# A change to a kernel

A Trainium2 kernel in raw Bass. Each change is traced through the code before it is run; then its result is given, and at the end why.

## The inputs

From the reference program:

~~~python
kernel_name = 'mk_xattn_ffn_d2_seqx_r8_96eee0'
~~~

The reference program's inputs, by name, type and shape:

~~~text
x: float32 [8, 256, 128]
ctx_1024: float32 [8, 256, 128]
itok_BxS_8_8191: int32 [8, 256]
itok_BxS2_1_8191: int32 [8, 256]
mask_BxSxS2_if1: int32 [8, 256, 256]
L0_xattn_wq_w: float32 [128, 128]
L0_xattn_wq_b: float32 [128]
L0_xattn_wk_w: float32 [128, 128]
L0_xattn_wk_b: float32 [128]
L0_xattn_wv_w: float32 [128, 128]
L0_xattn_wv_b: float32 [128]
L0_xattn_wo_w: float32 [128, 128]
L0_xattn_wo_b: float32 [128]
L0_ffn_Wg: float32 [128, 8]
L0_ffn_bg: float32 [8]
L0_ffn_W1: float32 [8, 128, 512]
L0_ffn_b1: float32 [8, 512]
L0_ffn_W2: float32 [8, 512, 128]
L0_ffn_b2: float32 [8, 128]
L1_xattn_W_q: float32 [128, 128]
L1_xattn_W_k: float32 [128, 128]
L1_xattn_W_v: float32 [128, 128]
L1_xattn_W_o: float32 [128, 128]
L1_ffn_W_fc: float32 [512, 128]
L1_ffn_W_proj: float32 [128, 512]
~~~

## The kernel

This version passes the check below. Parts that the changes do not touch are left out, as marked.

~~~python
from contextlib import ExitStack
import numpy as np
import concourse.bass as bass
from concourse import mybir
F32 = mybir.dt.float32
F16 = mybir.dt.float16
BF16 = mybir.dt.bfloat16
I32 = mybir.dt.int32
U32 = mybir.dt.uint32
ALU = mybir.AluOpType
ACT = mybir.ActivationFunctionType
AX = mybir.AxisListType
P = 128
B, S, D, H = 8, 256, 128, 16
DH = D // H
QT = S // P
NT = B * QT
HG = 4
NG = H // HG
NE, HID = 8, 512
# ... lines 21 to 24 left out
W_CHUNK = W_BLOCKS // B
# ... lines 26 to 36 left out
def constants():
    eye = np.eye(P, dtype=np.float32)
    before = np.triu(np.ones((P, P), np.float32), 1)
# ... lines 40 to 45 left out
    slope_col = np.tile(slopes.astype(np.float32), B)[:, None]
# ... lines 47 to 55 left out
def layer(index, sem):
    names = ["ctx_loaded", "norm_own", "xvar", "xrstd", "xn_ready", "xnT_done", "xnT_copied",
             "q_done", "q_copied", "k_done", "k_copied", "v_done", "v_copied", "q_hi", "q_lo",
# ... lines 59 to 61 left out
    ly = {n: sem(f"L{index}_{n}") for n in names}
    ly.update(index=index, bias=index == 0, position=index == 1)
    if ly["position"]:
# ... lines 65 to 69 left out
def build(nc, t, out):
    with ExitStack() as ctx:
        def sb(name, shape, dt=F32):
            return ctx.enter_context(nc.sbuf_tensor(name, shape, dt))
        def psum(name, shape, dt=F32):
# ... lines 75 to 81 stand in the diff
        W = {}
        for L in range(2):
            for n in "qkvo":
                W[n, L] = sb(f"w{n}{L}", [P, D])
        qkb = sb("qkb", [P, 3])
        qkbs = sb("qkbs", [P, 2])
        vb = sb("vb", [P, D])
        ob = sb("ob", [P, D])
        ctxT = [sb(f"ctxT{i}", [P, S]) for i in range(2)]
        xn = [sb(f"xn{i}", [P, QT, D]) for i in range(2)]
# ... lines 92 to 100 left out
        qf, kf = sb("qf", [P, S]), sb("kf", [P, S])
        q_hi = [sb(f"q_hi{i}", [P, S], F16) for i in range(2)]
        q_lo = [sb(f"q_lo{i}", [P, S], F16) for i in range(2)]
# ... lines 104 to 112 left out
        Pt = [sb(f"Pt{i}", [P, HG, QT * S]) for i in range(NG)]
# ... lines 114 to 116 left out
        attn = sb("attn", [P, QT, D])
# ... lines 118 to 131 left out
        mask_least = sb("mask_least", [P, 1])
        mask_hit = sb("mask_hit", [P, 1])
        mask_any = sb("mask_any", [P, 1], I32)
        mk = {n: sem(f"mask_{n}") for n in ("raw", "bias", "own", "count", "any")}
        layers = ly = [layer(0, sem), layer(1, sem)]
        loaded, loaded_x, loaded_late, pos_stored = sem("loaded"), sem("loaded_x"), sem("loaded_late"), sem("pos_stored")
# ... lines 138 to 144 stand in the diff
        b1c = sb("b1c", [P, HC, NE])
        braw = sb("braw", [P, NE * D // P])
        brest = sb("brest", [P, NE * D // P])
        bparts = sb("bparts", [P, PARTS, NE * D // P], F16)
        b2rows = sb("b2rows", [P, NE * D], F16)
        ones16 = sb("ones16", [P, P], F16)
        wg = sb("wg", [P, NE])
        bg = sb("bg", [P, NE])
        xn2 = Pt[2][:, :, :].rearrange("p i (t d) -> p (i t) d", d=D)
        before = sb("before", [P, P])
# ... lines 155 to 158 left out
        onehot = sb("onehot", [P, NT, NE])
# ... lines 160 to 162 left out
        gate = sb("gate", [P, NT])
# ... lines 164 to 184 left out
        xn_dram = nc.dram_tensor("normed_x", (NT * P, D), F32).ap()
        ys_dram = nc.dram_tensor("sorted_y", (SLOT_TILES * P, D), F32).ap()
        gT = [sb(f"gT{i}", [P, S]) for i in range(2)]
        st_all = sb("st_all", [P, NT, 6])
        mv_all = sb("mv_all", [P, NT, 2])
        ve_all = sb("ve_all", [P, NT])
        rstd_all = sb("rstd_all", [P, NT])
        xt = [sb(f"xt{i}", [P, D]) for i in range(XT_BUFS)]
        x_t = [sb(f"x_t{i}", [P, P]) for i in range(X_BUFS)]
# ... lines 194 to 204 stand in the diff
        wpr = sb("wpr", [P, HC, D])
        hr, h2 = ([Pt[n][:, 2 * i:2 * i + 2, :].rearrange("p a (k n) -> p (a k) n", k=QT) for i in range(2)]
                  for n in range(2))
        mem = [Pt[2 + i][:, :, :].rearrange("p i (k n) -> p (i k) n", n=S) for i in range(2)]
        spike = [sb(f"spike{i}", [P, STEPS, S], F16) for i in range(2)]
# ... lines 210 to 212 left out
        fin = [sb(f"fin{i}", [P, QT, D]) for i in range(2)]
        ff = {n: sem(f"ff_{n}") for n in ("norm_own", "var", "rstd", "xn", "xT", "xTc", "h", "relu", "sq", "y",
                                          "yc", "mem", "above", "spike", "count", "out", "stored0", "stored1")}
        block = ctx.enter_context(nc.Block())
        def slots_loop(eng, slot_fn):
            for s in range(-3, B + 1):
# ... lines 219 to 221 left out
        def exists(s, d):
            return s is None or 0 <= s + d < B
        def attention_on_tensor(pe, ly, masked, ffn=None):
# ... lines 225 to 241 left out
            def scores(b, i, nxt, cur):
                for hh in range(2):
                    h = 2 * i + hh
                    if nxt:
                        if h == 0:
                            pe.wait_ge(ly["q_tile"], 64 * (b + 2))
                            pe.wait_ge(ly["k_rep"], 48 * (b + 2))
                            if ly["position"]:
# ... lines 250 to 252 left out
                    if cur and hh == 0:
# ... lines 254 to 257 left out
                    for n in range(QT):
                        if nxt:
                            first = p1(b + 1, h, n)
                        if cur:
# ... lines 262 to 264 left out
                if cur:
                    second.then_inc(ly["p2_done"], 1)
            def pv(b, par, g):
# ... lines 268 to 270 left out
                for k in range(QT):
                    for i in range(HG):
                        mm = pe.matmul(M[O_BANK[g]][32 * i:32 * i + 32, 0:S], Vt[par][:, k, HG * g + i, :],
                                       Pt[g][:, i, k * S:(k + 1) * S], start=(k == 0), stop=(k == QT - 1))
# ... lines 275 to 281 left out
            def slot_fn(b, par, s):
                new, nxt, cur, old, older = (exists(s, d) for d in (2, 1, 0, -1, -2))
                par1 = 1 - par
                if s == -1 and ly["bias"]:
                    pe.wait_ge(loaded_x, 16 * N_LOADS_X)
                    pe.matmul(M[1][:, 0:D], vb[:, :], W["o", 0][:, :], start=True, stop=True).then_inc(ly["vb_turned"], 1)
                def pair(i):
                    scores(b, i, nxt, cur)
# ... lines 290 to 299 left out
                gate = s == B and ly["bias"]
                pair(0)
                if ffn and s == B:
                    pe.wait_ge(ly["exp_done"], 8 * B - 1)
# ... lines 304 to 307 left out
                if cur:
# ... lines 309 to 315 left out
                if new:
                    pe.wait_ge(ly["xn_ready"], b + 3)
                    if cur:
                        pe.wait_ge(ly["mT_copied"], 2 * b + 2)
                    elif nxt:
# ... lines 321 to 323 left out
                    for q in range(QT):
                        mm = pe.transpose(M[0][:, q * P:(q + 1) * P], xn[par][:, q, :], eye[:, :])
                    mm.then_inc(ly["xnT_done"], 1)
                if gate:
# ... lines 328 to 336 left out
                if gate:
# ... lines 338 to 397 left out
        def keys_on_scalar(act, ly, b, nxt):
# ... lines 399 to 407 left out
            if b == -2:
                act.wait_ge(ly["k_hi"], 1)
                if ly["bias"]:
                    act.wait_ge(inited, INIT_TILES)
                for block in (0, 2):
                    act.dma_start(Kt[0][block:P:4, :, :], k_hi[:, :]).then_inc(ly["k_rep"], 16)
        def attention_on_scalar(act, ly, ffn=None):
            def o_copy(b, par, g):
                act.wait_ge(ly["pv_done"], 4 * b + g + 1)
                act.activation(Osb[par][:, g, :], M[O_BANK[g]][:, 0:S], ACT.Identity,
                               bias=rows[:, 2:3] if ly["position"] else 0.0).then_inc(ly["o_copied"], 1)
            def slot_fn(b, par, s):
                new, nxt, cur, old, older = (exists(s, d) for d in (2, 1, 0, -1, -2))
                def exp(i):
# ... lines 422 to 435 left out
                exp(0)
                if old:
                    o_copy(b - 1, 1 - par, 3)
                if ffn and s == B:
                    ffn_start(ffn, -2)
                if cur:
                    m_copy(b, 1)
                exp(1)
# ... lines 444 to 448 left out
                exp(2)
                if new:
                    act.wait_ge(ly["q_done"], b + 3)
                    if nxt:
                        act.wait_ge(ly["q_lo"], b + 2)
                    act.activation(qf[:, :], M[0][:, 0:S], ACT.Identity, bias=qkbs[:, 0:1] if ly["bias"] else 0.0,
                                   scale=QK / float(np.sqrt(DH))).then_inc(ly["q_copied"], 1)
                    act.wait_ge(ly["q_copied"], b + 3)
                    if cur:
                        act.wait_ge(ly["q_tile"], 64 * (b + 1))
                    act.activation(q_hi[par][:, :], qf[:, :], ACT.Copy).then_inc(ly["q_hi"], 1)
                    if s == -2:
                        act.wait_ge(ly["q_hi"], 1)
                        for block in range(2):
                            act.dma_start(Qt[0][block:P:4, :, :], q_hi[par][:, :]).then_inc(ly["q_tile"], 16)
                exp(3)
                gate = s == B and ly["bias"]
                if gate:
# ... lines 467 to 472 left out
                if gate:
# ... lines 474 to 476 left out
                if nxt and ly["bias"]:
                    m_copy(b + 1, 0)
                exp(4)
                if ffn and s == B - 1:
                    ffn_start(ffn, -3)
                if nxt and ly["position"]:
                    m_copy(b + 1, 0)
                if cur:
# ... lines 485 to 487 left out
                exp(5)
                exp(6)
                if cur:
                    o_copy(b, par, 1)
                exp(7)
                if cur:
# ... lines 494 to 497 left out
        def norm_stats(v, b, own, var, applied=None):
            norm_sums(v, b, own)
            norm_moments(v, b, own, var, applied)
        def norm_sums(v, b, own):
            for q in range(QT):
                i = v.bn_stats(st6[:, q, :], X[:, b * QT + q, :])
            i.then_inc(own, 1)
        def norm_moments(v, b, own, var, applied):
            v.wait_ge(own, 2 * b + 1)
            carrier_on_vector(v)
            if applied:
                v.wait_ge(*applied)
            for q in range(QT):
                i = v.bn_aggr(mv[:, q, :], st6[:, q, :])
            i.then_inc(own, 1)
            v.wait_ge(own, 2 * b + 2)
            v.tensor_scalar(ve[:, :], mv[:, :, 1], EPS, None, ALU.add).then_inc(var, 1)
        def norm_apply(v, b, dst, rst, done):
            v.wait_ge(rst, b + 1)
            for q in range(QT):
                i = v.tensor_scalar(dst[:, q, :], X[:, b * QT + q, :], mv[:, q, 0:1], rstd[:, q:q + 1],
                                    ALU.subtract, ALU.mult)
            i.then_inc(done, 1)
        def norm_apply_on_gpsimd(pool, ly, b, nxt, par):
            pool.wait_ge(ly["xrstd"], b + 1)
            if nxt:
                pool.wait_ge(ly["xnT_done"], b - 1)
            for q in range(QT):
                i = pool.tensor_scalar(xn[par][:, q, :], X[:, b * QT + q, :], mv[:, q, 0:1], rstd[:, q:q + 1],
                                       ALU.subtract, ALU.mult)
            i.then_inc(ly["xn_ready"], 1)
        def norm_root(pool, b, var, rst):
            pool.wait_ge(var, b + 1)
            pool.tensor_tensor(rstd[:, :], ve[:, :], mhalf[:, 0:QT], ALU.pow).then_inc(rst, 1)
        def first_tiles_on_vector(v):
            v.tensor_scalar(Kt[0][:, :, :], Kt[0][:, :, :], rows[:, 0:1], None, ALU.add).then_inc(inited, 1)
            v.tensor_scalar(q_const[:, :, :], q_const[:, :, :], rows[0:KB, 1:2], None, ALU.add).then_inc(inited, 1)
        def other_tiles_on_vector(v):
            v.tensor_copy(eye16[:, :], eye[:, :]).then_inc(inited, 1)
            v.tensor_copy(eye_bf[:, :], eye[:, :]).then_inc(inited, 1)
            for i in range(1, NBUF):
                v.memset(Kt[i][:, :, :], 0.0).then_inc(inited, 1)
            v.memset(Vt[1][:, :, :, :], 0.0).then_inc(inited, 1)
            v.wait_ge(inited, INIT_SECOND)
            v.memset(Vt[1][:, :, :, DH], 1.0).then_inc(inited, 1)
            for i in range(1, NBUF):
                v.tensor_scalar(Kt[i][:, :, :], Kt[i][:, :, :], rows[:, 0:1], None, ALU.add).then_inc(inited, 1)
        def attention_on_vector(v, ly, ffn=None):
            def reduce(b, par, h):
# ... lines 547 to 549 left out
                v.tensor_reduce(nm[par][:, h // 8, :, h % HG, h // HG % 2], S1[h % 2][:, :, :], AX.X, ALU.max, negate=True)\
                 .then_inc(ly["max_done"], 1)
            def shift(b, par, half):
# ... lines 553 to 555 left out
                v.tensor_scalar(mparts[par][:, half, :, :, 0, :].rearrange("p q i g -> p (q i) g"),
                                nm[par][:, half, :, :, :].rearrange("p q i g -> p (q i) g"), 1.0 / MROW, None, ALU.mult) \
                 .then_inc(ly["m_parts"], 1)
            def o_norm(b, q):
# ... lines 560 to 564 left out
                    v.wait_ge(ly["aT_done"], b)
                v.tensor_tensor(attn[:, q, :].rearrange("p (h d) -> p h d", d=DH), ot[:, :, 0:DH],
                                rc[:, q, :].unsqueeze(2).to_broadcast([P, H, DH]), ALU.mult).then_inc(ly["ot_norm"], 1)
            def applied(b):
                if b:
                    return ly["xn_ready"], b
# ... lines 571 to 577 stand in the diff
                        reduce(b + 1, 1 - par, 2 * i + 1)
                if cur and ly["bias"]:
                    shift(b, par, 1)
# ... lines 581 to 593 stand in the diff
                if s == -1 and ly["bias"]:
                    v.wait_ge(ly["vb_turned"], 1)
                    v.tensor_tensor(ob[:, :], ob[:, :], M[1][:, 0:D], ALU.add).then_inc(ly["ob_made"], 1)
                r(1)
                if s == B and ly["bias"]:
                    v.wait_ge(ly["pv_done"], NG * B - 1)
# ... lines 600 to 603 left out
                if s == -2 and ly["bias"]:
                    other_tiles_on_vector(v)
                if old:
                    o_norm(b - 1, 1)
                r(3)
                if nxt and ly["bias"]:
                    shift(b + 1, 1 - par, 0)
# ... lines 611 to 620 stand in the diff
                    gate_stats(v, 0, GATE_AHEAD * QT)
                    gate_variances(v, 0, GATE_AHEAD * QT)
                r(5)
                if nxt:
                    v.wait_ge(ly["v_done"], b + 2)
                    if old:
# ... lines 627 to 629 left out
                if ffn and s == B - 1:
                    ffn_start(ffn, -2)
                r(6)
                if old:
                    v.wait_ge(ly["op_done"], b)
                    if ly["bias"]:
                        v.wait_ge(ly["x_biased"], b)
                    x = X[:, (b - 1) * QT:b * QT, :].rearrange("p q d -> p (q d)")
                    v.tensor_tensor(x, M[1][:, 0:S], x, ALU.add).then_inc(ly["x_added"], 1)
                r(7)
            slots_loop(v, slot_fn)
        def key_rests_on_gpsimd(pool, ly, b, nxt):
# ... lines 642 to 644 left out
            pool.tensor_tensor(k_lo[:, :], kf[:, :], k_hi[:, :], ALU.subtract).then_inc(ly["k_lo"], 1)
        def attention_on_gpsimd(pool, ly):
            def parts(b, par, half):
# ... lines 648 to 654 left out
                pool.tensor_scalar(rest, own, 1.0 / MROW, 0.0, ALU.mult, ALU.add).then_inc(ly["own"], 1)
                pool.wait_ge(ly["own"], base + 1)
                pool.tensor_copy(part[0], rest).then_inc(ly["own"], 1)
                pool.wait_ge(ly["own"], base + 2)
                pool.tensor_tensor(rest, rest, part[0], ALU.subtract).then_inc(ly["own"], 1)
                pool.wait_ge(ly["own"], base + 3)
                pool.tensor_copy(part[1], rest).then_inc(ly["own"], 1)
                pool.wait_ge(ly["own"], base + 4)
# ... lines 663 to 693 stand in the diff
                    pool.wait_ge(ly["ob_made"], 1)
                    pool.tensor_tensor(X[:, (b + 1) * QT:(b + 2) * QT, :], X[:, (b + 1) * QT:(b + 2) * QT, :],
# ... lines 696 to 701 stand in the diff
                    biases_on_gpsimd(pool)
                if s == 4 and ly["bias"]:
                    positions_on_gpsimd(pool)
            slots_loop(pool, slot_and_small_parts)
        def load_weights(sp, n):
            sp.dma_start(w_ff[:, W_CHUNK * n:W_CHUNK * n + W_CHUNK, :], t["w"][:, W_CHUNK * n:W_CHUNK * n + W_CHUNK, :]) \
# ... lines 708 to 710 left out
        def keys_on_sync(sp, ly, b, nxt):
# ... lines 712 to 722 left out
            if ly["position"]:
# ... lines 724 to 729 left out
        def attention_on_sync(sp, ly, late):
# ... lines 731 to 735 left out
            def slot_fn(b, par, s):
                new, nxt, cur = (exists(s, d) for d in (2, 1, 0))
                if new and cur:
                    sp.wait_ge(ly["v_done"], b + 1)
                    sp.wait_ge(ly["k_done"], b + 1)
                if s == -1 and ly["bias"]:
                    sp.wait_ge(inited, N_INIT)
                if new and not keys_ahead(ly, s):
                    context_on_sync(sp, ly, b, par)
                if cur:
                    rows_of_maximum(b, 1)
                    if ly["bias"]:
                        load_weights(sp, b)
                if new:
# ... lines 750 to 755 left out
                    if s > -2:
                        sp.wait_ge(ly["q_hi"], b + 3)
                        for block in range(2):
                            sp.dma_start(tile[block:P:4, :, :], q_hi[par][:, :]).then_inc(ly["q_tile"], 16)
                    sp.wait_ge(ly["q_lo"], b + 3)
                    sp.dma_start(tile[2:P:4, :, :], q_lo[par][:, :]).then_inc(ly["q_tile"], 16)
                    if not keys_ahead(ly, s):
                        keys_on_sync(sp, ly, b, nxt)
                if nxt:
                    rows_of_maximum(b + 1, 0)
                if s in (-1, 0, 1):
                    for dst, src in late[s + 1::3]:
# ... lines 768 to 773 stand in the diff
                ii = v.bn_stats(st_all[:, i, :], X[:, i, :])
            ii.then_inc(moe["norm_own"], 1)
        def gate_variances(v, start, end):
            n = 2 if start else 0
            v.wait_ge(moe["norm_own"], n + 1)
            for i in range(start, end):
                ii = v.bn_aggr(mv_all[:, i, :], st_all[:, i, :])
            ii.then_inc(moe["norm_own"], 1)
            v.wait_ge(moe["norm_own"], n + 2)
            v.tensor_scalar(ve_all[:, start:end], mv_all[:, start:end, 1], EPS, None, ALU.add).then_inc(moe["var"], 1)
        def gate_norms(v, start, end):
            v.wait_ge(moe["rstd"], 2 if start else 1)
            for b in range(start, end):
                for i in range(b * QT, b * QT + QT):
                    ii = v.tensor_scalar(xn2[:, i, :], X[:, i, :], mv_all[:, i, 0:1], rstd_all[:, i:i + 1],
                                         ALU.subtract, ALU.mult)
                ii.then_inc(moe["xn"], 1)
        def gate_on_vector(v):
            gate_stats(v, GATE_AHEAD * QT, NT)
            gate_variances(v, GATE_AHEAD * QT, NT)
            gate_norms(v, GATE_AHEAD, B)
            v.wait_ge(loaded_late, 16 * N_LATE)
            v.wait_ge(moe["gm"], B)
            v.tensor_tensor(logit[:, :, :], S1[0][:, 0, 0:NT * NE].rearrange("p (t e) -> p t e", e=NE),
                            bg[:, :].unsqueeze(1).to_broadcast([P, NT, NE]), ALU.add).then_inc(moe["logit"], 1)
# ... lines 799 to 804 left out
        def gate_products(pe, start, end):
            if start == 0:
                pe.wait_ge(loaded_late, 16 * N_LATE)
                pe.wait_ge(ly[0]["max_done"], H * B)
            for b in range(start, end):
                if b < B:
                    pe.wait_ge(moe["xn"], b + 1)
# ... lines 812 to 824 left out
        def gate_on_tensor(pe):
            gate_products(pe, GATE_AHEAD, B + 1)
            pe.wait_ge(moe["onehot"], 1)
            oh = onehot[:, :, :].rearrange("p t e -> p (t e)")
            pe.matmul(M[0][:, 0:P], before[:, :], oh, start=True, stop=True).then_inc(moe["ranks"], 1)
            pe.matmul(M[1][:, 0:P], ones32[:, :], oh, start=True, stop=True).then_inc(moe["ranks"], 1)
# ... lines 831 to 836 left out
        def gate_copies(act, start, end):
            for b in range(start, end):
# ... lines 839 to 843 left out
        def gate_on_scalar(act):
            gate_copies(act, GATE_AHEAD, B)
            act.wait_ge(moe["r"], 5)
            act.activation(t2[:, :, :].rearrange("p t e -> p (t e)"), t1[:, :, :].rearrange("p t e -> p (t e)"),
                           ACT.Exp).then_inc(moe["exp"], 1)
        def route_on_vector(v):
# ... lines 850 to 857 left out
            step(v.tensor_reduce(top[:, :], logit[:, :, :], AX.X, ALU.max))
            step(v.tensor_tensor(t1[:, :, :], logit[:, :, :], top[:, :].unsqueeze(2).to_broadcast(te), ALU.is_equal))
            step(v.tensor_tensor(t2[:, :, :], t1[:, :, :], num, ALU.mult))
            step(v.tensor_reduce(first[:, :], t2[:, :, :], AX.X, ALU.min))
            v.tensor_tensor(onehot[:, :, :], num, first[:, :].unsqueeze(2).to_broadcast(te), ALU.is_equal).then_inc(moe["onehot"], 1)
            step(v.tensor_tensor(t1[:, :, :], logit[:, :, :], top[:, :].unsqueeze(2).to_broadcast(te), ALU.subtract))
            v.wait_ge(moe["ranks"], 2)
            step(v.tensor_copy(tot[:, :, :], M[1][:, 0:P].rearrange("p (t e) -> p e t", e=NE)))
            step(v.tensor_tensor_scan(cum[:, :, :].rearrange("p e t -> p (e t)"), route_c[:, 1, :],
                                      tot[:, :, :].rearrange("p e t -> p (e t)"), 0.0, ALU.mult, ALU.add))
            step(v.tensor_scalar(cnt_i[:, :], cum[:, :, NT - 1], float(P - 1), None, ALU.add))
            step(v.tensor_scalar(cnt_s[:, :], cnt_i[:, :], 7, None, ALU.arith_shift_right))
            step(v.tensor_copy(ntile[:, :], cnt_s[:, :]))
            step(v.tensor_tensor_scan(tend[:, :], ones32[:, 0:NE], ntile[:, :], 0.0, ALU.mult, ALU.add))
            step(v.tensor_tensor(tstart[:, :], tend[:, :], ntile[:, :], ALU.subtract))
            step(v.tensor_tensor(rbase[:, :, :], cum[:, :, :], tot[:, :, :], ALU.subtract))
            step(v.scalar_tensor_tensor(rbase[:, :, :], tstart[:, :].unsqueeze(2).to_broadcast([P, NE, NT]), float(P),
                                        rbase[:, :, :], ALU.mult, ALU.add))
            step(v.tensor_tensor(cum[:, :, :], M[0][:, 0:P].rearrange("p (t e) -> p e t", e=NE), rbase[:, :, :], ALU.add))
            step(v.tensor_tensor(cum[:, :, :], cum[:, :, :], onehot[:, :, :].rearrange("p t e -> p e t"), ALU.mult))
            step(v.tensor_reduce(slotf[:, :], cum[:, :, :].rearrange("p e t -> p t e"), AX.X, ALU.add))
            v.tensor_copy(slot[:, :], slotf[:, :]).then_inc(moe["slots"], 1)
            v.wait_ge(moe["slots"], 1)
            step(v.tensor_scalar(tile_i[:, :], slot[:, :], 7, None, ALU.arith_shift_right))
            step(v.tensor_copy(tile_of[:, :], tile_i[:, :]))
            step(v.scalar_tensor_tensor(within[:, :], tile_of[:, :], -float(P), slotf[:, :], ALU.mult, ALU.add))
            ij = [P, NT, SLOT_TILES]
            step(v.tensor_tensor(is_tile_of[:, :, :], tile_of[:, :].unsqueeze(2).to_broadcast(ij),
                                 route_c[:, 2, 0:SLOT_TILES].unsqueeze(1).to_broadcast(ij), ALU.is_equal))
            v.tensor_tensor(token_at[:, :, :], is_tile_of[:, :, :], route_c[:, 3, 0:NT].unsqueeze(2).to_broadcast(ij),
                            ALU.mult).then_inc(moe["tokens_known"], 1)
# ... lines 889 to 895 left out
            step(v.tensor_tensor(cmp[:, :, :], tend[:, :].unsqueeze(1).to_broadcast(je),
                                 route_c[:, 2, 0:SLOT_TILES].unsqueeze(2).to_broadcast(je), ALU.is_le))
            step(v.tensor_reduce(expf[:, :], cmp[:, :, :], AX.X, ALU.add))
            v.tensor_scalar(expert[:, :], expf[:, :], float(NE - 1), None, ALU.min).then_inc(moe["slots"], 1)
            v.wait_ge(moe["exp"], 1)
            step(v.tensor_reduce(gsum[:, :], t2[:, :, :], AX.X, ALU.add))
            v.reciprocal(gate[:, :], gsum[:, :]).then_inc(moe["gate"], 1)
        def biases_on_gpsimd(pool):
            pool.wait_ge(loaded_late, 16 * N_LATE)
            pool.memset(b2rows[:, :], 0.0).then_inc(moe["bsplit"], 1)
            pool.tensor_scalar(brest[:, :], braw[:, :], WS, 0.0, ALU.mult, ALU.add).then_inc(moe["bsplit"], 1)
# ... lines 907 to 909 left out
            pool.tensor_tensor(brest[:, :], brest[:, :], bparts[:, 0, :], ALU.subtract).then_inc(parts_made, 1)
# ... lines 911 to 913 left out
            pool.tensor_tensor(bparts[:, 2, :], brest[:, :], bparts[:, 1, :], ALU.subtract).then_inc(moe["bsplit"], 1)
        def positions_on_gpsimd(pool):
            pool.tensor_copy(pos_f[:, :], pos_i[:, :]).then_inc(parts_made, 1)
            pool.wait_ge(parts_made, 3)
            pool.tensor_scalar(pos_r[:, :], pos_f[:, :], slope[:, 0:1], SC / MROW, ALU.mult, ALU.mult).then_inc(parts_made, 1)
# ... lines 919 to 921 left out
            pool.tensor_tensor(pos_r[:, :], pos_r[:, :], pos_parts[:, PARTS, :], ALU.subtract).then_inc(parts_made, 1)
# ... lines 923 to 925 left out
            pool.tensor_tensor(pos_parts[:, PARTS + 2, :], pos_r[:, :], pos_parts[:, PARTS + 1, :], ALU.subtract).then_inc(parts_made, 1)
        def mask_raw(n):
            return Pt[n][:, :, :].rearrange("p i n -> p (i n)").bitcast(I32)
# ... lines 929 to 934 left out
        def mask_on_vector(v, i):
            if i:
                v.wait_ge(mk["bias"], i)
                v.tensor_reduce(mask_min[:, i - 1:i], mask_bias[:, i - 1, :], AX.X, ALU.min).then_inc(mk["own"], 1)
            if i % 2 == 0:
                v.wait_ge(mk["raw"], 16 * (i // 2 + 1))
            v.tensor_scalar(mask_bias[:, i, :], mask_raw(i // 8)[:, i % 8 * S:i % 8 * S + S], 0.0, MASKED,
                            ALU.is_equal, ALU.mult).then_inc(mk["bias"], 1)
        def mask_count_on_vector(v):
            v.wait_ge(mk["bias"], NT)
            v.tensor_reduce(mask_min[:, NT - 1:NT], mask_bias[:, NT - 1, :], AX.X, ALU.min).then_inc(mk["own"], 1)
            v.wait_ge(mk["own"], NT)
            v.tensor_reduce(mask_least[:, :], mask_min[:, :], AX.X, ALU.min).then_inc(mk["own"], 1)
# ... lines 948 to 951 left out
        def mask_on_tensor(pe):
            pe.wait_ge(mk["own"], NT + 2)
            pe.wait_ge(moe["hf"], SLOT_TILES)
            pe.matmul(S2[0][:, 0, 0, 0:1], ones32[:, :], mask_hit[:, :], start=True, stop=True).then_inc(mk["count"], 1)
        def inputs_on_gpsimd(pool, start, end):
            for j in range(start, end):
                if j >= XT_BUFS:
                    pool.wait_ge(moe["tT"], j - XT_BUFS + 1)
                pool.indirect_dma_start(xt[j % XT_BUFS][:, :], None, xn_dram,
                                        bass.IndirectOffsetOnAxis(ap=source[:, j:j + 1].bitcast(U32), axis=0)) \
                    .then_inc(moe["xt"][j % XT_BUFS], 16)
        def gather(pool, start, end):
# ... lines 964 to 970 stand in the diff
            inputs_on_gpsimd(pool, 0, XT_BUFS)
            key_rests_on_gpsimd(pool, ly[1], -2, False)
            inputs_on_gpsimd(pool, XT_BUFS, SLOT_TILES)
# ... lines 974 to 980 stand in the diff
            for s in range(-3, SLOT_TILES + 2):
                slot_fn(s)
        def reused(b):
            return not isinstance(b, int) or b >= 2
        def normed_on_sync(sp, start, end):
            sp.wait_ge(moe["xn"], end)
            rows_out = xn_dram.rearrange("(i p) d -> p i d", p=P)
            sp.dma_start(rows_out[:, start * QT:end * QT, :], xn2[:, start * QT:end * QT, :]).then_inc(moe["xn_stored"], 16)
        def experts_on_sync(sp):
            context_on_sync(sp, ly[1], -2, 0)
            def store(j):
                sp.wait_ge(moe["ysb"], j + 1)
                sp.dma_start(ys_dram.rearrange("(j p) d -> j p d", p=P)[j, :, :], ysb[j % Y_BUFS][:, :]) \
# ... lines 994 to 1001 left out
        def experts_on_tensor(pe):
            pe.wait_ge(moe["slots"], 2)
            pe.wait_ge(moe["weights"], 16 * B)
            pe.wait_ge(moe["brows"], 16 * PARTS)
            first_keys_on_tensor(pe, ly[1])
            def second_weights(e, c):
                w = w_ff[:, NE * HC:, :].rearrange("p (e c) n -> p e (c n)", e=NE)
                return w[:, bass.ds(e, 1), c * P:(c + 1) * P].rearrange("p e n -> p (e n)")
            def experts_of(j, n):
                _, values = nc.values_load_multi_w_load_instructions(
                    expert[0:1, j:j + n], engines=[mybir.EngineType.PE], min_val=0, max_val=NE - 1,
                    skip_runtime_bounds_check_because="a tile's expert is a count of experts, clamped to the last")
                return values
            def first(j):
                pe.wait_ge(moe["w1"], j + 1)
                pe.wait_ge(moe["xc"], j + 1)
                if j >= H_BUFS:
                    pe.wait_ge(moe["hf"], j - H_BUFS + 1)
# ... lines 1020 to 1023 left out
            def turn(j):
# ... lines 1025 to 1027 left out
                if j >= 2:
                    pe.wait_ge(moe["xc"], j - 1)
                pe.transpose(M[j % 2][:, 0:P], xt[j % XT_BUFS][:, :], eye[:, :]).then_inc(moe["tT"], 1)
            def second(j, e):
                pe.wait_ge(moe["hf"], j + 1)
                if j >= 2:
                    pe.wait_ge(moe["ysb"], j - 1)
                o = S1[j % 2][:, 0, 0:D]
                for c in range(HC):
                    pe.matmul(o, hf[j % HF_BUFS][:, c * P:(c + 1) * P], second_weights(e, c), start=(c == 0), stop=False)
                pe.matmul(o, ones16[:, :], b2rows[:, bass.ds(e * D, D)], start=False, stop=True).then_inc(moe["y"], 1)
# ... lines 1039 to 1050 left out
        def experts_on_scalar(act):
            keys_on_scalar(act, ly[1], -2, False)
            act.wait_ge(moe["slots"], 2)
            for j in range(SLOT_TILES):
# ... lines 1055 to 1058 left out
                for c in range(HC):
                    i = act.activation(hf[j % HF_BUFS][:, c * P:(c + 1) * P],
                                       S2[j % H_BUFS // 2][:, j % 2, c // 2, (c % 2) * P:(c % 2 + 1) * P],
                                       ACT.Silu, bias=b1c[:, c, bass.ds(e, 1)])
                i.then_inc(moe["hf"], 1)
        def experts_on_vector(v):
            def w1_of(e):
                w = w_ff[:, 0:NE * HC, :].rearrange("p (e c) n -> p e (c n)", e=NE)
                return w[:, bass.ds(e, 1), :].rearrange("p e n -> p (e n)")
            v.wait_ge(moe["slots"], 2)
            v.wait_ge(moe["weights"], 16 * B)
            def slot_fn(s):
                if is_tile(s + 3):
# ... lines 1072 to 1075 left out
                    v.tensor_copy(w1_t[j % X_BUFS][:, :, :].rearrange("p c n -> p (c n)"),
                                  w1_of(e)).then_inc(moe["w1"], 1)
                    v.wait_ge(moe["tT"], j + 1)
                    v.tensor_copy(x_t[j % X_BUFS][:, :], M[j % 2][:, 0:P]).then_inc(moe["xc"], 1)
                if is_tile(s - 1):
                    j = s - 1
                    v.wait_ge(moe["y"], j + 1)
                    if j >= Y_BUFS:
                        v.wait_ge(moe["stored"][j % Y_BUFS], 16 * (j // Y_BUFS))
                    v.tensor_copy(ysb[j % Y_BUFS][:, :], S1[j % 2][:, 0, 0:D]).then_inc(moe["ysb"], 1)
                if 0 <= s - 3 < NT:
                    mask_on_vector(v, s - 3)
# ... lines 1088 to 1100 stand in the diff
            for s in range(-1, 2):
                slot_fn(s, s % 2, s)
            with eng.Fori(1, 2) as i:
                for par in range(2):
                    slot_fn(2 * i + par, par, None)
            for s in range(4, 10):
                slot_fn(s, s % 2, s)
        def ffn_on_vector(v):
            def apply(b, par):
                if reused(b):
                    v.wait_ge(ff["xT"], b - 1)
                norm_apply(v, b, xn[par], ff["rstd"], ff["xn"])
            def membrane(b, par, new):
# ... lines 1114 to 1117 left out
                for k in range(1, STEPS):
                    if k > 1:
                        v.wait_ge(ff["mem"], base + 2 * k - 2)
                    elif not isinstance(b, int) or b >= 1:
                        v.wait_ge(ff["mem"], base)
                    v.scalar_tensor_tensor(tmp[:, :], mem[par][:, k - 1, :], BETA, mem[par][:, 0, :], ALU.mult, ALU.add) \
                        .then_inc(ff["mem"], 1)
                    v.wait_ge(ff["mem"], base + 2 * k - 1)
                    v.scalar_tensor_tensor(mem[par][:, k, :], mem[par][:, k - 1, :], 1.0, tmp[:, :], ALU.is_gt, ALU.subtract,
# ... lines 1127 to 1129 left out
            def result(b, par):
# ... lines 1131 to 1133 left out
                v.scalar_tensor_tensor(fin[par][:, :, :].rearrange("p q d -> p (q d)"), S1[1][:, 0, :], 1.0 / STEPS,
                                       X[:, bass.ds(QT * b, QT), :].rearrange("p q d -> p (q d)"),
                                       ALU.mult, ALU.add).then_inc(ff["out"], 1)
            def slot_fn(b, par, s):
                if exists(s, 3):
                    norm_stats(v, b + 3, ff["norm_own"], ff["var"], (ly[1]["xn_ready"], B) if s == -3 else None)
# ... lines 1140 to 1146 left out
        def ffn_on_gpsimd(pool):
            for b in range(B):
                norm_root(pool, b, ff["var"], ff["rstd"])
        def ffn_on_tensor(pe):
            def slot_fn(b, par, s):
                if s == -1:
                    pe.wait_ge(ly[1]["x_added"], B)
# ... lines 1154 to 1161 left out
                if exists(s, 3):
                    pe.wait_ge(ff["xn"], b + 4)
                    if s != -3:
                        pe.wait_ge(ff["xTc"], b + 3)
                    for q in range(QT):
                        mm = pe.transpose(S1[0][:, q, 0:P], xn[1 - par][:, q, :], eye[:, :])
                    mm.then_inc(ff["xT"], 1)
                if exists(s, 1):
# ... lines 1170 to 1172 left out
                    for q in range(QT):
                        for c in range(HC):
                            mm = pe.matmul(M[1 - par][:, q * D:(q + 1) * D], h2[1 - par][:, c, q * P:(q + 1) * P], wpr[:, c, :],
# ... lines 1176 to 1186 left out
        def ffn_on_scalar(act):
            def slot_fn(b, par, s):
                if exists(s, -1):
# ... lines 1190 to 1192 left out
                    act.activation(above[:, :, :], mem[1 - par][:, 0:STEPS, :], ACT.Relu, bias=minus_one[:, :]) \
# ... lines 1194 to 1220 left out
        def ffn_on_sync(sp):
            for b in range(B):
# ... lines 1223 to 1225 left out
            for par in range(2):
                sp.wait_ge(ff[f"stored{par}"], 16 * (B // 2))
        @block.sync
        def _(sp):
            first = QT * 2
            context_on_sync(sp, ly[0], -2, 0)
            for dst, src in [(W["k", 0][:, :], t["wk0"]), (X[:, 0:first, :], t["x"][:, 0:first, :]), (W["q", 0][:, :], t["wq0"])]:
                sp.dma_start(dst, src).then_inc(loaded, 16)
            for dst, src in [(X[:, first:NT, :], t["x"][:, first:NT, :]), (W["v", 0][:, :], t["wv0"]),
# ... lines 1235 to 1240 left out
            late += [(pos_i[b * H:(b + 1) * H, :], t["pos"][b:b + 1, :].partition_broadcast(H)) for b in range(B)]
            assert len(late) == N_LATE
            sp.wait_ge(inited, INIT_TILES)
# ... lines 1244 to 1251 left out
            normed_on_sync(sp, GATE_AHEAD, B)
# ... lines 1253 to 1266 left out
        def _(act):
# ... lines 1268 to 1271 left out
            act.wait_ge(inited, 1)
            act.activation(table_warm[:, :], mhalf[:, 0:1], ACT.Exp).then_inc(warmed, 1)
            act.wait_ge(inited, INIT_KEYS)
# ... lines 1275 to 1279 left out
            attention_on_scalar(act, ly[1], ffn)
            ffn_loop(act, ffn)
        @block.vector
        def _(v):
            v.memset(mhalf[:, :], -0.5).then_inc(inited, 1)
# ... lines 1285 to 1297 stand in the diff
            v.wait_ge(loaded, 16 * N_LOADS)
            v.tensor_scalar(qkbs[:, 0:1], qkb[:, 0:1], QK / float(np.sqrt(DH)), None, ALU.mult).then_inc(inited, 1)
            v.tensor_scalar(qkbs[:, 1:2], qkb[:, 1:2], QK, None, ALU.mult).then_inc(inited, 1)
            v.tensor_scalar(vb[:, :], ones32[:, :], qkb[:, 2:3], None, ALU.mult).then_inc(inited, 1)
            attention_on_vector(v, ly[0])
# ... lines 1303 to 1326 left out
def kernel(**inputs):
# ... lines 1328 to 1332 left out
    arrays = {
        "x": lay(a["x"].reshape(NT, P, D).transpose(1, 0, 2)),
# ... lines 1335 to 1340 left out
        "w": lay(np.concatenate([a["L0_ffn_W1"].transpose(1, 0, 2).reshape(P, NE * HC, P),
                                 a["L0_ffn_W2"].reshape(NE, HC, P, D).transpose(2, 0, 1, 3).reshape(P, NE * HC, D)], axis=1)),
        "braw": lay(a["L0_ffn_b2"].reshape(P, NE * D // P)),
        "b1c": lay(a["L0_ffn_b1"].reshape(NE, HC, P).transpose(2, 1, 0)),
        "wfc": lay(a["L1_ffn_W_fc"].T),
        "wpr": lay(a["L1_ffn_W_proj"].T.reshape(HC, P, D).transpose(1, 0, 2)),
# ... lines 1347 to 1356 left out
    out = nc.dram_tensor("out", (B, S, D), F32, kind="ExternalOutput").ap()
# ... lines 1358 to 1360 left out
~~~

## The check

Each version is built for the chip and then run in the instruction-level simulator with its race detector on. The run must end, and the outputs must be finite and agree with the reference within bounds. A version can fail by a data race, a semaphore race, a deadlock, NaN or inf, wrong values, a read of memory that it has not written, or a refusal by the build. The simulator fills memory that was never written with NaN and refuses most reads of bytes that still belong to an earlier tile.

## Change 1, to the kernel above

~~~diff
--- before.py
+++ after.py
@@ -75,7 +75,7 @@
             return ctx.enter_context(nc.psum_tensor(name, shape, dt))
         def sem(name):
             return ctx.enter_context(nc.semaphore(name))
-        X = sb("X", [P, NT + QT, D])
+        X = sb("X", [P, NT, D])
         eye = sb("eye", [P, P])
         eye16 = sb("eye16", [P, P], F16)
         rows = sb("rows", [P, 3])
@@ -138,7 +138,7 @@
         inited, zeroed = sem("inited"), sem("zeroed")
         N_LOADS, N_LOADS_X, N_LATE = 6, 4, 21
         N_PARTS_MADE = 8
-        INIT_KEYS, INIT_TILES, INIT_SECOND, N_INIT = 15, 18, 23, 26
+        INIT_KEYS, INIT_TILES, INIT_SECOND, N_INIT = 14, 17, 22, 25
         pos_dram = nc.dram_tensor("pos_parts_dram", (B, H, KS, S), F16).ap()
         parts_made = sem("parts_made")
         w_ff = sb("w_ff", [P, W_BLOCKS, P])
@@ -194,11 +194,11 @@
         w1_t = [sb(f"w1_t{i}", [P, HC, P]) for i in range(X_BUFS)]
         hf = [sb(f"hf{i}", [P, HID]) for i in range(HF_BUFS)]
         ysb = [sb(f"ysb{i}", [P, D]) for i in range(Y_BUFS)]
-        yg = Pt[3][:, :, :].rearrange("p i (t d) -> p (i t) d", d=D)
+        yg = w_ff[:, 0:NT, :]
         moe = {n: sem(f"moe_{n}") for n in (
             "weights", "bsplit", "brows", "xn_stored", "rows_known", "tokens_known", "sourced", "source",
             "norm_own", "var", "rstd", "xn", "xT", "xTc", "gm", "logit",
-            "r", "exp", "gate", "onehot", "ranks", "slots", "tT", "xc", "w1", "h", "hf", "y", "ysb", "gathered0", "gathered1", "gathered", "x")}
+            "r", "exp", "gate", "onehot", "ranks", "slots", "tT", "xc", "w1", "h", "hf", "y", "ysb", "gathered0", "gathered1", "gathered2", "gathered3", "gathered", "x", "scaled", "mixed")}
         moe["xt"] = [sem(f"moe_xt{i}") for i in range(XT_BUFS)]
         moe["stored"] = [sem(f"moe_stored{i}") for i in range(Y_BUFS)]
         wfc = sb("wfc", [P, HID])
@@ -571,7 +571,7 @@
                 return (layers[0]["xn_ready"], B) if ly["position"] else None
             def slot_fn(b, par, s):
                 nxt, cur, old = (exists(s, d) for d in (1, 0, -1))
-                ahead = s is None or s <= 5
+                ahead = s is None or s <= B - 4
                 def r(i):
                     if nxt:
                         reduce(b + 1, 1 - par, 2 * i)
@@ -581,13 +581,25 @@
                 r(0)
                 if s == -1 and ly["bias"]:
                     v.wait_ge(loaded_x, 16 * N_LOADS_X)
-                gathering = ly["position"] and s == -1
-                if s == -2 and ly["position"]:
-                    v.wait_ge(moe["gathered1"], 16 * QT)
-                    add_experts(v, QT, 2 * QT)
-                if ahead and cur:
+                if ly["position"] and s < 0:
+                    if s == -1:
+                        add_experts(v, 2)
+                    if s != -2:
+                        norm_sums(v, b + 3, ly["norm_own"])
+                    norm_moments(v, b + 3, ly["norm_own"], ly["xvar"], applied(b + 3))
+                    if s == -3:
+                        add_experts(v, 1)
+                        norm_sums(v, 1, ly["norm_own"])
+                    if s < -1:
+                        norm_apply(v, b + 3, xn[1 - par], ly["xrstd"], ly["xn_ready"])
+                    if s == -2:
+                        v.wait_ge(ly["q_hi"], 1)
+                        v.tensor_tensor(q_lo[par][:, :], qf[:, :], q_hi[par][:, :], ALU.subtract).then_inc(ly["q_lo"], 1)
+                elif ahead and cur:
+                    if ly["position"] and b + 3 >= MIX:
+                        v.wait_ge(moe["mixed"], b + 3 - MIX + 1)
                     norm_sums(v, b + 3, ly["norm_own"])
-                elif ahead and not gathering:
+                elif ahead:
                     norm_stats(v, b + 3, ly["norm_own"], ly["xvar"], applied(b + 3))
                 if s == -3 and ly["bias"]:
                     first_tiles_on_vector(v)
@@ -611,10 +623,8 @@
                 r(4)
                 if ahead and cur:
                     norm_moments(v, b + 3, ly["norm_own"], ly["xvar"], applied(b + 3))
-                if gathering:
-                    v.wait_ge(moe["gathered"], 16 * (NT - 2 * QT))
-                    add_experts(v, 2 * QT, NT)
-                    norm_stats(v, b + 3, ly["norm_own"], ly["xvar"], applied(b + 3))
+                if ly["position"] and s == -1:
+                    add_experts(v, 3)
                 if ffn and s == B - 1:
                     ffn_start(ffn, -3)
                 if s == B - 1 and ly["bias"]:
@@ -663,31 +673,30 @@
                 pool.tensor_tensor(part[2], rest, part[1], ALU.subtract).then_inc(ly["m_parts"], 1)
             def slot_fn(b, par, s):
                 new, nxt, cur = (exists(s, d) for d in (2, 1, 0))
-                gathering = ly["position"] and s == -1
                 if cur and ly["position"]:
                     parts(b, par, 1)
-                if s < 0 and not gathering:
+                if s < 0 and ly["position"]:
+                    norm_root(pool, b + 3, ly["xvar"], ly["xrstd"])
+                    if s == -3:
+                        gather(pool, 2 * QT + 1, 2 * QT + 2)
+                    if s == -2:
+                        gather(pool, 2 * QT + 2, 2 * QT + 8)
+                elif s < 0:
                     norm_root(pool, b + 3, ly["xvar"], ly["xrstd"])
                     norm_apply_on_gpsimd(pool, ly, b + 3, nxt, 1 - par)
-                if s == -3 and ly["position"]:
-                    gather(pool, 2 * QT, 2 * QT + 3)
-                elif s == -3:
+                if s == -3 and ly["bias"]:
                     key_rests_on_gpsimd(pool, ly, -2, False)
                 if new:
                     if cur:
                         pool.wait_ge(ly["q_tile"], 64 * (b + 1))
-                    pool.wait_ge(ly["q_hi"], b + 3)
-                    pool.tensor_tensor(q_lo[par][:, :], qf[:, :], q_hi[par][:, :], ALU.subtract).then_inc(ly["q_lo"], 1)
+                    if s > -2 or ly["bias"]:
+                        pool.wait_ge(ly["q_hi"], b + 3)
+                        pool.tensor_tensor(q_lo[par][:, :], qf[:, :], q_hi[par][:, :], ALU.subtract).then_inc(ly["q_lo"], 1)
                     if cur and ly["position"]:
                         parts(b + 1, 1 - par, 0)
                     if not keys_ahead(ly, s):
                         key_rests_on_gpsimd(pool, ly, b, nxt)
-                    elif ly["position"]:
-                        gather(pool, 2 * QT + 3, NT)
-                    if gathering:
-                        norm_root(pool, b + 3, ly["xvar"], ly["xrstd"])
-                        norm_apply_on_gpsimd(pool, ly, b + 3, nxt, 1 - par)
-                if 0 <= s <= 5:
+                if 0 <= s <= B - 4:
                     norm_root(pool, b + 3, ly["xvar"], ly["xrstd"])
                     norm_apply_on_gpsimd(pool, ly, b + 3, nxt, 1 - par)
                 if nxt and ly["bias"]:
@@ -696,6 +705,11 @@
                                        ob[:, :].unsqueeze(1).to_broadcast([P, QT, D]), ALU.add).then_inc(ly["x_biased"], 1)
                 if nxt and ly["position"] and not (new and cur):
                     parts(b + 1, 1 - par, 0)
+                if ly["position"] and s == -1:
+                    norm_apply_on_gpsimd(pool, ly, b + 3, nxt, 1 - par)
+                    gather(pool, 2 * QT + 8, NT)
+                if ly["position"] and 0 <= s < B - MIX:
+                    mix_on_gpsimd(pool, b + MIX)
             def slot_and_small_parts(b, par, s):
                 slot_fn(b, par, s)
                 if s == 3 and ly["bias"]:
@@ -768,6 +782,7 @@
                         sp.dma_start(dst, src).then_inc(loaded_late, 16)
             slots_loop(sp, slot_fn)
         GATE_AHEAD = B - 2
+        MIX = 4
         def gate_stats(v, start, end):
             v.wait_ge(ly[0]["x_added"], end // QT)
             for i in range(start, end):
@@ -964,7 +979,7 @@
             for i in range(start, end):
                 pool.indirect_dma_start(yg[:, i, :], None, ys_dram,
                                         bass.IndirectOffsetOnAxis(ap=slot[:, i:i + 1].bitcast(U32), axis=0)) \
-                    .then_inc(moe[f"gathered{i // QT}" if i < 2 * QT else "gathered"], 16)
+                    .then_inc(moe[f"gathered{i // QT}" if i < MIX * QT else "gathered"], 16)
         def gather_on_gpsimd(pool):
             pool.wait_ge(moe["source"], 1)
             pool.wait_ge(moe["xn_stored"], 16 * 2)
@@ -974,7 +989,7 @@
             pool.wait_ge(moe["slots"], 1)
             for i in range(Y_BUFS):
                 pool.wait_ge(moe["stored"][i], 16 * len(range(i, SLOT_TILES, Y_BUFS)))
-            gather(pool, 0, 2 * QT)
+            gather(pool, 0, 2 * QT + 1)
         def is_tile(j):
             return 0 <= j < SLOT_TILES
         def tiles_loop(slot_fn):
@@ -1088,13 +1103,22 @@
             tiles_loop(slot_fn)
             mask_count_on_vector(v)
             v.wait_ge(moe["gate"], 1)
-            v.wait_ge(moe["gathered0"], 16 * QT)
-            add_experts(v, 0, QT)
-        def add_experts(v, start, end):
-            for i in range(start, end):
+            add_experts(v, 0)
+        def add_experts(v, b):
+            v.wait_ge(moe[f"gathered{b}"], 16 * QT)
+            for i in range(b * QT, b * QT + QT):
                 ii = v.scalar_tensor_tensor(X[:, i, :], yg[:, i, :], gate[:, i:i + 1], X[:, i, :], ALU.mult, ALU.add)
             ii.then_inc(moe["x"], 1)
-            v.wait_ge(moe["x"], 1 if start == 0 else 2 if start == QT else 3)
+            v.wait_ge(moe["x"], b + 1)
+        def mix_on_gpsimd(pool, b):
+            ys = yg[:, b * QT:b * QT + QT, :]
+            if b == MIX:
+                pool.wait_ge(moe["gate"], 1)
+                pool.wait_ge(moe["gathered"], 16 * (NT - MIX * QT))
+            pool.tensor_tensor(ys, ys, gate[:, b * QT:b * QT + QT].unsqueeze(2).to_broadcast([P, QT, D]), ALU.mult) \
+                .then_inc(moe["scaled"], 1)
+            pool.wait_ge(moe["scaled"], b - MIX + 1)
+            pool.tensor_tensor(X[:, b * QT:b * QT + QT, :], X[:, b * QT:b * QT + QT, :], ys, ALU.add).then_inc(moe["mixed"], 1)
         def ffn_start(slot_fn, s):
             slot_fn(s, s % 2, s)
         def ffn_loop(eng, slot_fn):
@@ -1285,13 +1309,12 @@
             v.memset(minus_one[:, :], -1.0).then_inc(inited, 1)
             v.memset(ones32[:, :], 1.0).then_inc(inited, 1)
             v.memset(ones16[:, :], 1.0 / WS).then_inc(inited, 1)
-            v.memset(X[:, NT:NT + QT, :], 0.0).then_inc(inited, 1)
             v.memset(Kt[0][:, :, :], 0.0).then_inc(inited, 1)
             v.memset(q_const[:, :, :], 0.0).then_inc(inited, 1)
             for i in range(2):
                 v.memset(mparts[i][:, :, :, :, :, :], 0.0).then_inc(inited, 1)
             v.memset(Vt[0][:, :, :, :], 0.0).then_inc(inited, 1)
-            v.wait_ge(inited, 10)
+            v.wait_ge(inited, 9)
             for i in range(2):
                 v.memset(mparts[i][:, :, :, :, PARTS:2 * PARTS, :].rearrange("p a q i k g -> p (a q i) (k g)"), MROW).then_inc(inited, 1)
             v.memset(Vt[0][:, :, :, DH], 1.0).then_inc(inited, 1)
~~~

### Trace

**Step 1. The hunks in order.**
- `X` shrinks from NT+QT = 18 tiles to NT = 16.
- The `INIT_*` constants each drop by one.
- `yg` moves from `Pt[3]` to `w_ff[:, 0:NT, :]`. Semaphores `gathered2`, `gathered3`, `scaled` and `mixed` are added.
- `ahead` becomes `s <= B - 4`, which is 4.
- The vector slot in the position layer takes `norm_apply` for tiles 0 and 1, `q_lo` of tile 0, per-tile `add_experts`, and waits on `mixed`.
- The gpsimd slot gets a regrouped gather, `q_lo` skipped once, `norm_apply` of tile 2 moved to the end of s=-1, and `mix_on_gpsimd`.
- `MIX = 4`. `gather` picks its semaphore by `MIX * QT`, and the first gather covers 0..4.
- `add_experts(v, b)` is rewritten and `mix_on_gpsimd` is new.
- The memset of the pad of `X` goes, and the wait of 10 becomes 9.

**Step 2. Is the pad of `X` still read?** With B = 8, s runs -3..8. Formerly s=5 normed tile 8, which is X[16:18]. Now `ahead` and gpsimd's `0 <= s <= B - 4` both end at s=4, tile 7, X[14:16]. `xn_ready` ends at 8 instead of 9. The printed waits need at most 8: PE's `b + 3` at s=5, `layers[0]["xn_ready"], B`, and the FFN's `ly[1]["xn_ready"], B`. The load fills 0:NT, and `result` stays inside X[:, 14:16]. Nothing printed touches index 16.

**Step 3. The init counts.** New order: mhalf 1, minus_one 2, ones32 3, ones16 4, Kt[0] 5, q_const 6, mparts 8, Vt[0] 9, and the wait is 9. Then mparts 11, Vt[0] 12, qkbs 14 (`INIT_KEYS` 14), vb 15, first tiles 17 (`INIT_TILES`). eye16 and eye_bf make 19. The old 23 implies two further `Kt`, so 21, and Vt[1] gives 22 (`INIT_SECOND`). Three more give 25 (`N_INIT`). Every constant matches. Waits on literals inside the omitted gpsimd block are not visible; counts 1 to 4 keep their meaning.

**Step 4. Does a gather overwrite live weights?** `yg` covers blocks 0..15. NE*HC = 32, so these are W1 blocks, read only by vector's copies into `w1_t`; `second_weights` starts at block 32. Before `gather(pool, 0, 2 * QT + 1)`, gpsimd waits for every `stored[i]` in full. Each store waited for `ysb`, which follows `y`, `hf`, and PE's `pe.wait_ge(moe["w1"], j + 1)`. Hence every W1 copy has ended. The weight loads precede too, since vector waits `moe["weights"], 16 * B`. The shape [P,16,128] matches D = P = 128. The overwrite is ordered.

**Step 5. Gather counts.** Tiles 0..4 go first, 5 at s=-3, 6..11 at s=-2, 12..15 at s=-1, so each once. Tiles 0,1 feed `gathered0`; 2,3 `gathered1`; 4,5 `gathered2`; 6,7 `gathered3`; 8..15 `gathered`, 128 in all. The waits are 32 each and 16*(16-8) = 128. Two DMAs share a semaphore, but each wait asks for their whole sum, which the Trainium skill's DMA page makes the point where all data has landed.

**Step 6. Vector and gpsimd at s=-3.** Tile 0 has x≥1 from the experts phase. `norm_sums(0)` gives own 1, the aggregate 2, and `ve` gives xvar 1. `add_experts(v, 1)` needs `gathered1`, issued before this slot, then waits x≥2. `norm_sums(1)` gives own 3. It rewrites `st6`, yet `v.wait_ge(own, 2 * b + 2)` already closed the aggregates of tile 0. `norm_apply(0)` waits xrstd≥1. gpsimd's `norm_root(0)` needs only xvar 1 and comes first in its slot. par = 1, so xn[0] is written, and PE transposes xn[0] at s=-2 after xn_ready≥1.

**Step 7. s=-2.** `norm_moments(1)` waits own≥3 and xn_ready≥1, so `mv` and `rstd` of tile 0 are no longer in use. Own becomes 4, xvar 2. gpsimd's `norm_root(1)` precedes its gather, and vector writes xn[1]. Can the new `v.wait_ge(ly["q_hi"], 1)` deadlock? Scalar's `q_hi` needs `q_done` 1, from PE on xn[0], already ready. At s=-2 PE has no `nxt` or `cur`, and vector's `v_done` copy begins at s=-1. Scalar's `q_lo` wait is under `nxt`. Nothing printed on that path awaits a later vector instruction. Some copies of `xnT` stand in omitted lines.

`q_lo[0]` is written once: gpsimd skips exactly s=-2 in the position layer. Its old reader, layer 0's DMA into `Qt`, was awaited through `q_tile` before scores that vector later reduced. Count 2 comes from gpsimd after `q_hi` 2; scalar reaches that only after `q_lo`≥1, so the two increments are ordered.

**Step 8. s=-1.** Vector runs r(0) on tile 0 scores, then `add_experts(v, 2)` with both gathers already issued. `norm_sums(2)` gives own 5, and moments wait xn_ready≥2. gpsimd's early `norm_root(2)` waits xvar 3. Could r(0) need gpsimd's later work? Tile 0's scores need `q_tile` 64 (`q_lo` now from vector) and `k_rep` 48 (keys done during the experts), not tile 1's `q_lo`. gpsimd then makes `q_lo` 2, the key rests, `parts(0)`, and `norm_apply(2)` into xn[0] after `xnT_done`≥1. That gives xn_ready 3, needed by PE only at s=0. `add_experts(v, 3)` after r(4) waits x≥4, before `norm_sums(3)` at s=0. No circular wait is visible.

**Step 9. The mixed tiles.** At s=0 gpsimd runs `norm_root(3)`, `norm_apply(3)`, then `mix_on_gpsimd(4)`: gate≥1, gathered≥128, scaled≥1, mixed 1. At s=1 vector waits 4-4+1 = 1 before `norm_sums(4)`. gpsimd's s=0 work needs vector's s=-1 and s=0 reductions and xvar 4, and nothing from vector's s=1, so no cycle. In the middle, s=2: vector waits mixed 2, made at s=1. Last: mix(7) at s=3 gives 4, awaited at s=4 for tile 7.

Does gpsimd's `norm_apply(4)` read its own unfinished write? It waits xrstd 5, behind xvar 5, behind vector's wait on mixed 1; that orders the read after the write. Tile b's residual add comes at s=b+1, later than its mix. All operands are fp32 SBUF [P,2,128] with a broadcast [P,2], the form already used for `ob`.

**Step 10. Removed waits and reuse.** The old full-gather wait protected `yg` in `Pt[3]`; `Pt[3]` no longer carries gathers. In the FFN, vector waits ly[1] xn_ready 8 before `mv` is overwritten, and v_done 8 at s=6 follows the last transpose of xn. `MIX` is assigned in `build` before the block bodies run. Four semaphores are added; the omitted names prevent a total. SBUF use falls.

**Step 11. Weighing.** No fault was found. The riskiest new access is the gather into `w_ff`, closed by the full `stored` waits before the first gather. Next is vector's wait on `q_hi` at s=-2, whose visible producers need nothing later from vector. The remaining doubt lies in omitted lines: literal `inited` waits and the semaphore total. The forecast is that the version passes.

Verdict before the run: it passes the check (chance of passing: 86 in 100).

### Result

The version passed the check. It also gave the right result on a Trainium2 chip.

## Why change 1 passed

A near version failed with a data race:

~~~text
RaceCondition: Single-core race (core 0)
WRITE(Pt3) without proper synchronization with prior op WRITE(Pt3) which is Pool instruction #140, but this WRITE is only synchronized with Pool instructions through #135.
Prior Instruction I-889 :  PL TensorTensor wait:S[moe_gathered]>=128 out=[dt.float32@Pt3_set+1024:[[2048, 128], [1, 256]]] in=[dt.float32@Pt3_set+1024:[[2048, 128], [1, 256]], dt.float32@gate_set+8:[[16, 128], [1, 2], [0, 128]]] op=AluOpType.mult  update:S[moe_scaled]++1
[cut]
~~~

From that version to this one:

~~~diff
--- before.py
+++ after.py
@@ -76,5 +76,5 @@
         def sem(name):
             return ctx.enter_context(nc.semaphore(name))
-        X = sb("X", [P, NT + QT, D])
+        X = sb("X", [P, NT, D])
         eye = sb("eye", [P, P])
         eye16 = sb("eye16", [P, P], F16)
@@ -139,5 +139,5 @@
         N_LOADS, N_LOADS_X, N_LATE = 6, 4, 21
         N_PARTS_MADE = 8
-        INIT_KEYS, INIT_TILES, INIT_SECOND, N_INIT = 15, 18, 23, 26
+        INIT_KEYS, INIT_TILES, INIT_SECOND, N_INIT = 14, 17, 22, 25
         pos_dram = nc.dram_tensor("pos_parts_dram", (B, H, KS, S), F16).ap()
         parts_made = sem("parts_made")
@@ -195,5 +195,5 @@
         hf = [sb(f"hf{i}", [P, HID]) for i in range(HF_BUFS)]
         ysb = [sb(f"ysb{i}", [P, D]) for i in range(Y_BUFS)]
-        yg = Pt[3][:, :, :].rearrange("p i (t d) -> p (i t) d", d=D)
+        yg = w_ff[:, 0:NT, :]
         moe = {n: sem(f"moe_{n}") for n in (
             "weights", "bsplit", "brows", "xn_stored", "rows_known", "tokens_known", "sourced", "source",
@@ -572,5 +572,5 @@
             def slot_fn(b, par, s):
                 nxt, cur, old = (exists(s, d) for d in (1, 0, -1))
-                ahead = s is None or s <= 5
+                ahead = s is None or s <= B - 4
                 def r(i):
                     if nxt:
@@ -697,5 +697,5 @@
                     if not keys_ahead(ly, s):
                         key_rests_on_gpsimd(pool, ly, b, nxt)
-                if 0 <= s <= 5:
+                if 0 <= s <= B - 4:
                     norm_root(pool, b + 3, ly["xvar"], ly["xrstd"])
                     norm_apply_on_gpsimd(pool, ly, b + 3, nxt, 1 - par)
@@ -1310,5 +1310,4 @@
             v.memset(ones32[:, :], 1.0).then_inc(inited, 1)
             v.memset(ones16[:, :], 1.0 / WS).then_inc(inited, 1)
-            v.memset(X[:, NT:NT + QT, :], 0.0).then_inc(inited, 1)
             v.memset(Kt[0][:, :, :], 0.0).then_inc(inited, 1)
             v.memset(q_const[:, :, :], 0.0).then_inc(inited, 1)
@@ -1316,5 +1315,5 @@
                 v.memset(mparts[i][:, :, :, :, :, :], 0.0).then_inc(inited, 1)
             v.memset(Vt[0][:, :, :, :], 0.0).then_inc(inited, 1)
-            v.wait_ge(inited, 10)
+            v.wait_ge(inited, 9)
             for i in range(2):
                 v.memset(mparts[i][:, :, :, :, PARTS:2 * PARTS, :].rearrange("p a q i k g -> p (a q i) (k g)"), MROW).then_inc(inited, 1)
~~~

The riskiest point is the late mixing. `mix_on_gpsimd` scales `yg` in place and adds it into `X` during slots 0 to 3, after layer 1's attention is running. `yg = w_ff[:, 0:NT, :]` makes this safe. Those are W1 blocks; the gathers start only after every `stored[i]` wait, so W1's readers have ended, and `load_weights(sp, b)` runs only under `if ly["bias"]:`, so nothing printed but the gathers and the scaling themselves writes `w_ff` in layer 1.

The near version kept `yg` in `Pt[3]`. Its message names the Pool TensorTensor that waits `moe_gathered>=128` and writes `Pt3_set+1024`, where tile 8 begins; its 256 elements are tiles 8 and 9, the first product of `mix_on_gpsimd(pool, 4)`. A later write of Pt3 is ordered only through Pool instruction #135, while this one is #140. The message is cut before the second writer; likely it is ScalarE's exponentials into `Pt[3]`, whose lines are left out. In the kernel before the change the same bytes were safe because vector added every remaining tile at s == -1, behind `v.wait_ge(moe["gathered"], 16 * (NT - 2 * QT))`.

The rule, from the message: a write needs synchronization with another engine's prior write of the same bytes.

The trace in hindsight. The forecast was right. Step 4 decided it, with step 10's remark that "`Pt[3]` no longer carries gathers"; step 9's semaphore counts hold on recount. Step 4 covers the earlier readers and loads but does not quote the guard `if ly["bias"]:` that rules out a later weight load. False in step 2: "`result` stays inside X[:, 14:16]"; with b from 0 to 7 it spans X[:, 0:16], and only its last trip is 14:16. Inexact in step 9: "the form already used for `ob`"; `ob` is [P, D] broadcast by `unsqueeze(1)` over the tiles, while `gate` is [P, 2] broadcast by `unsqueeze(2)` over the last dimension, as vector does with `rc`. The pass settles the doubts of steps 3, 7 and 10 that rested on left-out lines: the literal `inited` waits, the `xnT` copies and the semaphore total.

To carry over. When work on a borrowed buffer is moved later, list every later writer of the host buffer as well as its earlier readers, and check which wait orders each against the moved accesses.
